# A change to a kernel

A Trainium2 kernel in raw Bass. Each change is traced through the code before it is run; then its result is given, and at the end why.

## The inputs

From the reference program:

~~~python
kernel_name = 'mk_audio_tower_d2_tok_audfeat768_r4_a84fa1'
~~~

The reference program's inputs, by name, type and shape:

~~~text
x: float32 [16, 256, 192]
L0_tok_w: float32 [192, 1]
L0_tok_b: float32 [1]
L0_attn_Wq: float32 [192, 192]
L0_attn_bq: float32 [192]
L0_attn_Wk: float32 [192, 192]
L0_attn_bk: float32 [192]
L0_attn_Wv: float32 [192, 192]
L0_attn_bv: float32 [192]
L0_attn_Wo: float32 [192, 192]
L0_attn_bo: float32 [192]
L0_attn_ws: float32 [16]
L0_attn_bs: float32 [1]
L0_ffn_W1: float32 [768, 192]
L0_ffn_b1: float32 [768]
L0_ffn_W2: float32 [192, 768]
L0_ffn_b2: float32 [192]
L0_ffn_s_gelu: float32 []
L0_ffn_s_out: float32 []
L1_attn_Wq: float32 [192, 192]
L1_attn_bq: float32 [192]
L1_attn_Wk: float32 [192, 192]
L1_attn_bk: float32 [192]
L1_attn_Wv: float32 [192, 192]
L1_attn_bv: float32 [192]
L1_attn_Wo: float32 [192, 192]
L1_attn_bo: float32 [192]
L1_ffn_W1: float32 [16, 192, 192]
L1_ffn_b1: float32 [16, 192]
L1_ffn_W2: float32 [16, 192, 192]
L1_ffn_b2: float32 [16, 192]
L1_ffn_Wg: float32 [16, 192]
L1_ffn_bg: float32 [16]
~~~

## The kernel

This version passes the check below. Parts that the changes do not touch are left out, as marked.

~~~python
from contextlib import ExitStack
import concourse.bass as bass
from concourse import mybir
F32 = mybir.dt.float32
BF16 = mybir.dt.bfloat16
I32 = mybir.dt.int32
U32 = mybir.dt.uint32
U8 = mybir.dt.uint8
ALU = mybir.AluOpType
ACT = mybir.ActivationFunctionType
AX = mybir.AxisListType
RMAX = bass.bass_isa.ReduceOp.max
B, N, D = 16, 256, 192
KEEP = int(round(N * 0.7))
TA = 128
TB = KEEP - TA
TILES = ((0, TA), (1, TB))
HEADS, HD = 12, 16
DA, DB = 128, D - 128
SLOTS = B + 2
# ... lines 21 to 25 left out
GROUPS = -(-UNITS // UG)
BODY = 2 * GROUPS
DVE_UNITS = 10
CHUNK = 4
CHUNKS = -(-GROUPS // CHUNK)
PT_COLS = GROUPS * 128
VC = HD + 1
# ... lines 33 to 36 left out
C2 = 1.4426950408889634
ROUNDS = HEADS // 4
PAIRS = HEADS // 2
EXPERTS = 16
XT = (B * KEEP + EXPERTS * 127) // 128
MAGIC = 1.5 * 2.0 ** 23
def build(nc, I, out):
    ctx = ExitStack()
    with ctx:
        def sb(name, shape, dt=F32):
            return ctx.enter_context(nc.sbuf_tensor(name, shape, dt))
        def ps(name):
            return ctx.enter_context(nc.psum_tensor(name, [128, 512], F32))
        def sem(name):
            return ctx.enter_context(nc.semaphore(name))
        resid = sb("resid", [128, SLOTS, 2, D])
        work = sb("work", [128, 12288])
# ... lines 54 to 58 left out
        pt_region = sb("pt_region", [128, 9216])
# ... lines 60 to 63 left out
        def carve(shape):
            size = 1
            for n in shape[1:]:
                size *= n
            a = shared[0:shape[0], carved[0]:carved[0] + size]
            carved[0] += size
            if len(shape) == 2:
                return a
            names = "abc"[:len(shape) - 1]
            dims = {c: n for c, n in zip(names[1:], shape[2:])}
            return a.rearrange(f"p ({' '.join(names)}) -> p {' '.join(names)}", **dims)
        ident = sb("ident", [128, 128])
        iota_keep = sb("iota_keep", [128, KEEP])
        earlier = carve([128, 2, N])
# ... lines 78 to 107 left out
        inv_sum = sb("inv_sum", [128, 2, HEADS])
        ctx_sb = sb("ctx_sb", [128, 2, D])
        ctxT = [sb("ctxTa", [DA, KEEP]), sb("ctxTb", [DB + 1, KEEP])]
# ... lines 111 to 125 left out
        fx = [[sb(f"fx{n}a", [DA, KEEP]), sb(f"fx{n}b", [DB, KEEP])] for n in range(2)]
        fnorm = [normed, sb("fnorm1", [128, 2, D])]
        gelu = [pt_region[:, n * HW:(n + 1) * HW] for n in range(2)]
        hq = [pt_region[:, 2 * HW + n * HW // 2:2 * HW + (n + 1) * HW // 2].bitcast(BF16) for n in range(2)]
        y_sb = sb("y_sb", [128, 2, D])
        psum = ctx.enter_context(nc.psum_tensor("psum", [128, 8 * 512], F32))
# ... lines 132 to 147 stand in the diff
        KE = 2 * B * EXPERTS
        wg = [sb("wga", [DA, EXPERTS]), sb("wgb", [DB + 1, EXPERTS])]
        carved[0] = 0
        gxT = [[carve([DA, KEEP]), carve([DB + 1, KEEP])] for n in range(2)]
        lower = carve([128, 128])
# ... lines 153 to 164 left out
        base = sb("base", [128, EXPERTS])
# ... lines 166 to 171 left out
        xs = [carve([128, D]) for n in range(2)]
        exT = [[carve([DA, 128]), carve([DB + 1, 128])] for n in range(2)]
        eh = [carve([128, D]) for n in range(2)]
        ehT = [[carve([DA, 128]), carve([DB + 1, 128])] for n in range(2)]
        ey = [carve([128, D]) for n in range(2)]
# ... lines 177 to 191 stand in the diff
        x_scale = sb("x_scale", [128, 1])
        x_inv = sb("x_inv", [128, 1])
        xq = [sb(f"xq{n}", [128, 2, D], BF16) for n in range(2)]
# ... lines 195 to 204 stand in the diff
        x_loaded = sem("x_loaded")
        small_loaded = sem("small_loaded")
        w0_loaded = sem("w0_loaded")
# ... lines 208 to 266 left out
        w1_loaded = sem("w1_loaded")
        w1_step = sem("w1_step")
        w1_ready = sem("w1_ready")
        qv_blank = sem("qv_blank")
        n3_step = sem("n3_step")
# ... lines 272 to 296 stand in the diff
        e_zeroed = sem("e_zeroed")
        e_loaded = sem("e_loaded")
        n4_ready = sem("n4_ready")
# ... lines 300 to 323 left out
        def parts(g, lo, hi):
            hi = min(hi, units(g))
# ... lines 326 to 334 left out
        def staged(eng, step, lags, count=B):
            ahead, behind = lags
            first = max(4, behind + behind % 2)
            last = count - ahead - (count - ahead) % 2
            for i in range(first):
                step(i, i % 2)
            with eng.Fori(first // 2, last // 2) as j:
                for par in range(2):
                    step(2 * j + par, par)
            for i in range(last, count + behind):
                step(i, i % 2)
        def real(b, count=B):
            return not isinstance(b, int) or 0 <= b < count
        def need(eng, sem, value):
            if not isinstance(value, int) or value > 0:
                eng.wait_ge(sem, value)
        @block.sync
        def _(sp):
            xv = I["x"].rearrange("b (t p) d -> p (b t) d", p=128)
            for n in range(4):
                sp.dma_start(x_all[:, 8 * n:8 * n + 8, :], xv[:, 8 * n:8 * n + 8, :]).then_inc(x_loaded, 16)
            sp.wait_ge(scoresT_ready, 1)
            sp.dma_start(scores_dram, tok_rowsT[:, :]).then_inc(scores_stored, 16)
            sp.wait_ge(scores_stored, 16)
            flat = scores_dram.rearrange("k p -> (k p)")
            for n in range(4):
                cols = slice(n * B * N // 4, (n + 1) * B * N // 4)
                sp.dma_start(score_rows[:, cols], flat[cols].partition_broadcast(128)).then_inc(rows_loaded, 16)
            for r, (lo, hi) in enumerate(((0, DA), (DA, D))):
                sp.dma_start(w1q[r][:, :], I["L0_ffn_W1T"][lo:hi, :]).then_inc(wf_loaded, 16)
            sp.dma_start(w2f[:, :, :], I["L0_ffn_W2T"].rearrange("(c p) d -> p c d", p=128)).then_inc(wf_loaded, 16)
            sp.dma_start(b1_col[:, :], I["L0_ffn_b1_cols"]).then_inc(wf_loaded, 16)
            sp.dma_start(b2_row[:, :], I["L0_ffn_b2"].partition_broadcast(128)).then_inc(wf_loaded, 16)
            sp.dma_start(s_gelu[:, :], I["L0_ffn_s_gelu"].partition_broadcast(128)).then_inc(wf_loaded, 16)
            sp.dma_start(s_out[:, :], I["L0_ffn_s_out"].partition_broadcast(128)).then_inc(wf_loaded, 16)
            for n, name in enumerate("qkv"):
# ... lines 371 to 381 stand in the diff
            sp.wait_ge(e_consts, 1)
            sp.dma_start(xs_dram.rearrange("(j p) d -> p j d", p=128),
                         zeros[:, :].unsqueeze(1).to_broadcast([128, XT, D])).then_inc(e_zeroed, 16)
            for r, (lo, hi) in enumerate(((0, DA), (DA, D))):
                sp.dma_start(wg[r][0:hi - lo, :], I["L1_ffn_WgT"][lo:hi, :]).then_inc(e_loaded, 16)
            sp.dma_start(wg[1][DB:DB + 1, :], I["L1_ffn_bg"].rearrange("(o d) -> o d", o=1)).then_inc(e_loaded, 16)
            sp.wait_ge(added1, 2 * B)
            for dst, wt, bias in ((ew1, "L1_ffn_W1T", "L1_ffn_b1"), (ew2, "L1_ffn_W2T", "L1_ffn_b2")):
                for r, (lo, hi) in enumerate(((0, DA), (DA, D))):
                    sp.dma_start(dst[r][0:hi - lo, :].rearrange("p (e h) -> p e h", h=D),
                                 I[wt][:, lo:hi, :].rearrange("e p h -> p e h")).then_inc(e_loaded, 16)
                sp.dma_start(dst[1][DB:DB + 1, :], I[bias].rearrange("(o e) d -> o (e d)", o=1)).then_inc(e_loaded, 16)
            sp.wait_ge(sent, 16 * 2 * B)
            def expert_step(i, par):
                if real(i, XT):
                    need(sp, exT_psum, i - 1)
                    sp.dma_start(xs[par][:, :], xs_dram[bass.ds(128 * i, 128), :]).then_inc(xs_loaded[par], 16)
                if real(i - 4, XT):
                    sp.wait_ge(ey_ready, i - 3)
                    sp.dma_start(ys_dram[bass.ds(128 * (i - 4), 128), :], ey[par][:, :]).then_inc(ys_stored[par], 16)
            staged(sp, expert_step, (0, 4), XT)
            for b in range(B):
                sp.wait_ge(summed, b + 1)
                for t, rows in TILES:
                    sp.dma_start(out[b, t * TA:t * TA + rows, :], resid[0:rows, b + 1, t, :]).then_inc(stored, 16)
            sp.wait_ge(stored, 16 * 2 * B)
        @block.gpsimd
        def _(pool):
# ... lines 410 to 415 left out
            chain(pool.affine_select(out=ident[:, :], in_=ident[:, :], compare_op=ALU.not_equal, fill=1.0,
                                     base=0, pattern=[[-1, 128]], channel_multiplier=1))
# ... lines 418 to 420 left out
            chain(pool.affine_select(out=earlier[:, :, :], in_=earlier[:, :, :], compare_op=ALU.is_gt, fill=0.0,
                                     base=0, pattern=[[128, 2], [-1, N]], channel_multiplier=1))
            chain(pool.memset(ws_place[:, :, :], 1.0))
            chain(pool.affine_select(out=ws_place[:, :, :], in_=ws_place[:, :, :], compare_op=ALU.is_ge, fill=0.0,
                                     base=0, pattern=[[8 * HD, 4], [-HD, 32]], channel_multiplier=1))
# ... lines 426 to 439 stand in the diff
                    for r in range(2):
                        pool.memset(w1parts[n][m][r][:, :], 0.0)
            pool.memset(mx3[:, :], 0.0).then_inc(w1_step, 1)
# ... lines 443 to 451 left out
                sums(pool, args[(par * GROUPS + g) % 2], k_sb[par], q_cols[par], g, DVE_UNITS, UG).then_inc(args_pool, 1)
            pool.wait_ge(picked, B + 2)
            with pool.Fori(0, B // 2) as i:
# ... lines 455 to 463 stand in the diff
                pool.wait_ge(w1_step, at[0])
            for n in range(3):
                for r, rows in enumerate((DA, DB)):
                    src = wsrc[n][r][:, :].rearrange("p (h d) -> p h d", d=HD)
                    rest = wrest[0:rows, :].rearrange("p (h d) -> p h d", d=HD)
                    for m in range(3):
                        part = w1parts[n][m][r][:, :].rearrange("p (h c) -> p h c", h=HEADS)[:, :, 0:HD]
                        chain1(pool.tensor_copy(part, src))
                        if m < 2:
                            chain1(pool.tensor_tensor(rest, src, part, ALU.subtract))
                            src = rest
            pool.sem_inc(w1_ready, 1)
            pool.wait_ge(args_pool, B * GROUPS)
# ... lines 477 to 491 stand in the diff
            pool.memset(valid[:, :], 1.0)
            pool.memset(carry[:, :, :], 1.0)
            pool.iota(iota_e[:, :], pattern=[[1, EXPERTS]], base=-EXPERTS, channel_multiplier=0,
                      allow_small_or_imprecise_dtypes=True)
            pool.iota(iota_t[:, :], pattern=[[1, XT]], base=0, channel_multiplier=0,
                      allow_small_or_imprecise_dtypes=True).then_inc(e_consts, 1)
            pool.wait_ge(e_consts, 2)
            pool.affine_select(out=lower[:, :], in_=lower[:, :], compare_op=ALU.is_gt, fill=0.0,
                               base=0, pattern=[[1, 128]], channel_multiplier=-1)
            pool.affine_select(out=valid[:, 1::2], in_=valid[:, 1::2], compare_op=ALU.is_ge, fill=0.0,
                               base=TB - 1, pattern=[[0, B]], channel_multiplier=-1)
# ... lines 503 to 523 left out
        def _(act):
            sd = small_loaded
            act.dma_start(tok_w[:, :], I["L0_tok_w"].rearrange("d o -> (d o)").partition_broadcast(128)).then_inc(sd, 16)
            act.dma_start(tok_b[:, :], I["L0_tok_b"].partition_broadcast(128)).then_inc(sd, 16)
            act.dma_start(bs_neg[:, :], I["L0_attn_bs"].partition_broadcast(128)).then_inc(sd, 16)
            for h in range(8):
                act.dma_start(ws_col[HD * h:HD * h + HD, :], I["L0_attn_ws"].rearrange("(d o) -> d o", o=1)).then_inc(sd, 16)
# ... lines 531 to 556 left out
            def exps(n, slot):
                act.wait_ge(smax_done, n + 1)
                act.wait_ge(turned, n + 1)
                act.activation(p_sb[slot][:, :], s_sb[slot][:, :], ACT.Exp, bias=s_min[slot][:, :],
                               scale=-1.0).then_inc(exp_done, 1)
            with act.Fori(0, B // 2) as i:
                for par in range(2):
                    for g in range(GROUPS):
                        n = i * BODY + par * GROUPS + g
                        slot = (par * GROUPS + g) % 2
# ... lines 567 to 570 left out
                        act.activation(tanhs[slot][:, 0:w], args[slot][:, 0:w], ACT.Tanh).then_inc(tanh_done, 1)
# ... lines 572 to 577 left out
            def ffn_step(i, par):
                if real(i + 1):
# ... lines 580 to 584 left out
                    act.activation(x[1][:, :], bank_pre[0:DB, KEEP:2 * KEEP], ACT.Copy).then_inc(f_xT_ready, 1)
                if real(i):
                    if not isinstance(i, int) or i >= 2:
                        act.wait_ge(hq_ready, i - 1)
                    for c in range(HT):
                        if c % 2 == 0:
                            act.wait_ge(h_psum, HT // 2 * i + c // 2 + 1)
                        ins = act.activation(gelu[par][:, c * KEEP:(c + 1) * KEEP],
                                             ffn_banks[par][c // 2][:, c % 2 * KEEP:(c % 2 + 1) * KEEP],
                                             ACT.Gelu, bias=b1_col[:, c:c + 1], scale=w_scale[:, 0:1])
                    ins.then_inc(gelu_done, 1)
            ffn_step(-1, 1)
            staged(act, ffn_step, (1, 0))
# ... lines 598 to 632 stand in the diff
            act.preload_act_table(ACT.Gelu)
            act.wait_ge(e_consts, 4)
            def gate_step(i, par):
                act.wait_ge(gxT_psum, i + 1)
                need(act, gate_psum, i - 1)
                act.activation(gxT[par][0][:, :], bank_k[par][:, 0:KEEP], ACT.Copy)
                act.activation(gxT[par][1][0:DB, :], bank_k[par][0:DB, KEEP:2 * KEEP], ACT.Copy).then_inc(gxT_ready, 1)
            staged(act, gate_step, (0, 0))
            def expert_step(i, par):
# ... lines 642 to 645 left out
                if real(i - 3, XT):
# ... lines 647 to 649 left out
                    act.activation(ey[1 - par][:, :], out_banks[1 - par][:, 0:D], ACT.Copy).then_inc(ey_ready, 1)
            staged(act, expert_step, (0, 5), XT)
        @block.vector
        def _(dve):
# ... lines 654 to 667 left out
            dve.tensor_scalar(tok_score[:, :], tok_score[:, :], tok_b[:, :], None, ALU.add).then_inc(scores_ready, 1)
            dve.wait_ge(consts, 1)
            dve.tensor_scalar(ws_place[:, :, :], ws_place[:, :, :], ws_col[:, :], -1.0, ALU.mult, ALU.mult).then_inc(ws_ready, 1)
# ... lines 671 to 696 left out
            def tile_stats(slot):
                for t, rows in TILES:
                    ins = dve.bn_stats(stats[0:rows, 2 * slot + t, :], resid[0:rows, slot, t, :])
                return ins
# ... lines 701 to 752 left out
            def turn_out(b, par, c):
                last = min(CHUNK * c + CHUNK, GROUPS) - 1
                cols = (last + 1 - CHUNK * c) * 128
# ... lines 756 to 789 left out
            def smax(b, par, g):
                n = b * GROUPS + g
                slot = (par * GROUPS + g) % 2
# ... lines 793 to 870 left out
            def ffn_step(i, par):
# ... lines 872 to 874 left out
                if real(i - 2):
# ... lines 876 to 896 left out
                    tile_stats(b + 1).then_inc(f_added, 1)
                if real(i - 1):
# ... lines 899 to 901 left out
                    dve.tensor_scalar(g, g, inv_gelu[:, :], -128.0, ALU.mult, ALU.max).then_inc(quant_step, 1)
                    dve.wait_ge(quant_step, 2 * b + 1)
                    dve.tensor_scalar(g, g, 127.0, MAGIC, ALU.min, ALU.add).then_inc(quant_step, 1)
# ... lines 905 to 907 left out
                    dve.tensor_scalar(q, g, MAGIC, None, ALU.subtract).then_inc(hq_ready, 1)
            ffn_norm(0, 0)
            ffn_norm(1, 1)
# ... lines 911 to 918 stand in the diff
                    ins = dve.tensor_scalar(xn3[0:rows, bass.ds(k - 2, 1), :].rearrange("p o d -> p (o d)"),
                                            resid[0:rows, b + 1, t, :],
                                            mean[0:rows, bass.ds(k, 1)], rstd[0:rows, bass.ds(k, 1)],
                                            ALU.subtract, ALU.mult)
# ... lines 923 to 930 left out
            dve.tensor_reduce(x_max[:, :], mx3[:, :], AX.X, ALU.max).then_inc(x_maxed, 1)
            dve.wait_ge(x_alled, 1)
            dve.tensor_scalar(x_scale[:, :], x_allmax[:, :], 1.0 / 127.0, 1e-8, ALU.mult, ALU.max).then_inc(x3_step, 1)
            dve.wait_ge(x3_step, 1)
            dve.reciprocal(x_inv[:, :], x_scale[:, :]).then_inc(x3_step, 1)
# ... lines 936 to 946 left out
            def xq_make(c, par):
                need(dve, xqT_psum, c - 1)
                for t, rows in TILES:
                    ins = dve.tensor_scalar(xq[par][0:rows, t, :],
                                            xn3[0:rows, bass.ds(2 * c + t, 1), :].rearrange("p o d -> p (o d)"),
                                            MAGIC, None, ALU.subtract)
                ins.then_inc(xq_ready, 1)
            def xqT_out(c, par):
                dve.wait_ge(xqT_psum, c + 1)
# ... lines 956 to 969 stand in the diff
                    ins = dve.scalar_tensor_tensor(
# ... lines 971 to 1036 stand in the diff
            logits, hot, work_a, work_b = gate
            dve.memset(logits, 0.0).then_inc(g_step, 1)
            dve.wait_ge(g_step, 1)
            def gate_step(i, par):
                if real(i):
# ... lines 1042 to 1119 left out
        def _(pe):
# ... lines 1121 to 1140 left out
            def turn_tokens(bank, src):
                for r, (lo, hi) in enumerate(((0, DA), (DA, D))):
                    for t, rows in TILES:
                        ins = pe.transpose(bank[0:hi - lo, r * KEEP + t * TA:r * KEEP + t * TA + rows],
                                           src[0:rows, t, lo:hi], ident[0:rows, 0:rows])
                return ins
            def product(out, lhs, rhs):
                pe.matmul(out, lhs[0], rhs[0], start=True, stop=False)
                return pe.matmul(out, lhs[1], rhs[1], start=False, stop=True)
# ... lines 1150 to 1169 left out
            def score_group(b, par, g):
                n = b * GROUPS + g
                slot = (par * GROUPS + g) % 2
# ... lines 1173 to 1241 left out
            def ffn_step(i, par):
                if real(i + 1):
# ... lines 1244 to 1246 left out
                    turn_tokens(bank_pre, fnorm[1 - par]).then_inc(f_xT_psum, 1)
# ... lines 1248 to 1256 left out
                if real(i - 1):
# ... lines 1258 to 1261 left out
                    for t, rows in TILES:
                        for c in range(HT):
                            ins = pe.matmul(bank_out[0:rows, t * D:(t + 1) * D],
                                            hq[1 - par][:, c * KEEP + t * TA:c * KEEP + t * TA + rows], w2q[:, c, :],
                                            start=(c == 0), stop=(c == HT - 1))
                    ins.then_inc(y_psum, 1)
            ffn_step(-1, 1)
# ... lines 1269 to 1374 stand in the diff
            staged(pe, attn1_step, (1, 1))
            pe.wait_ge(e_loaded, 16 * 9)
            def gate_step(i, par):
                if real(i):
                    pe.wait_ge(n4_ready, 2 * i + 2)
                    need(pe, gxT_ready, i - 1)
                    turn_tokens(bank_k[par], fnorm[par]).then_inc(gxT_psum, 1)
# ... lines 1382 to 1392 left out
            pe.matmul(bank_pt[1][:, 0:KE], ones[:, :], hot, start=True, stop=True).then_inc(prefix_psum, 1)
# ... lines 1394 to 1448 left out
~~~

## The check

Each version is built for the chip and then run in the instruction-level simulator with its race detector on. The run must end, and the outputs must be finite and agree with the reference within bounds. A version can fail by a data race, a semaphore race, a deadlock, NaN or inf, wrong values, a read of memory that it has not written, or a refusal by the build. The simulator fills memory that was never written with NaN and refuses most reads of bytes that still belong to an earlier tile.

## Change 1, to the kernel above

~~~diff
--- before.py
+++ after.py
@@ -132,16 +132,15 @@
         bank_k0, bank_k1, bank_s0, bank_s1, bank_pta, bank_ptb, bank_pre, bank_out = (
             psum[:, 512 * n:512 * n + 512] for n in range(8))
         bank_k, bank_s, bank_pt = [bank_k0, bank_k1], [bank_s0, bank_s1], [bank_pta, bank_ptb]
-        pair_banks = [psum[:, 1024 * n:1024 * n + 1024].rearrange("p (e c) -> p e c", e=2)[:, :, 0:2 * KEEP]
-                      .rearrange("p e (t s) -> p e t s", t=2) for n in range(2)]
+        round_banks = psum[:, 0:2048].rearrange("p (j c) -> p j c", j=4)[:, :, 0:2 * KEEP]
+        bank_z, bank_pre2 = bank_pta, bank_ptb
         xn3 = work[:, 0:2 * B * D].rearrange("p (k d) -> p k d", d=D)
-        y1 = [work[:, 2 * B * D + n * 4 * KEEP:2 * B * D + (n + 1) * 4 * KEEP] for n in range(2)]
-        p1 = [work[:, 2 * B * D + (n + 2) * 4 * KEEP:2 * B * D + (n + 3) * 4 * KEEP] for n in range(2)]
-        ctx1 = work[:, 2 * B * D + 16 * KEEP:2 * B * D + 19 * KEEP]
-        inv1 = work[:, 2 * B * D + 19 * KEEP:2 * B * D + 22 * KEEP]
-        ctxn = work[:, 2 * B * D + 22 * KEEP:2 * B * D + 25 * KEEP]
-        PT1 = HEADS * KEEP
-        pt1 = [[pt_region[:, (2 * n + m) * PT1:(2 * n + m + 1) * PT1] for m in range(2)] for n in range(2)]
+        RW = 4 * 2 * KEEP
+        y1 = [work[:, 2 * B * D + n * RW:2 * B * D + (n + 1) * RW] for n in range(2)]
+        spread = work[:, 2 * B * D + 2 * RW:2 * B * D + 2 * RW + 2 * ROUNDS * 128].rearrange(
+            "p (t r c) -> p t r c", t=2, r=ROUNDS)
+        pt1 = [pt_region[:, n * ROUNDS * RW:(n + 1) * ROUNDS * RW].rearrange("p (h s t) -> p h s t", s=2, t=KEEP)
+               for n in range(2)]
         ew1 = [work[:, 0:EXPERTS * D], work[0:DB + 1, EXPERTS * D:2 * EXPERTS * D]]
         ew2 = [work[:, 2 * EXPERTS * D:3 * EXPERTS * D], work[0:DB + 1, 3 * EXPERTS * D:4 * EXPERTS * D]]
         xn4 = pt_region[:, 0:2 * B * D].rearrange("p (k d) -> p k d", d=D)
@@ -177,15 +176,13 @@
         xs_dram = nc.dram_tensor("xs_dram", (XT * 128, D), F32, kind="Internal").ap()
         ys_dram = nc.dram_tensor("ys_dram", (XT * 128, D), F32, kind="Internal").ap()
         ident16 = sb("ident16", [128, 128], BF16)
-        pick_sum = sb("pick_sum", [128, 128])
         wsrc = [[sb(f"wsrc{n}a", [DA, D]), sb(f"wsrc{n}b", [DB, D])] for n in range(3)]
         wrest = sb("wrest", [128, D])
         w1parts = [[[sb(f"w1p{n}{m}{r}", [rows, HEADS * (32 if n < 2 else HD)], BF16) for r, rows in enumerate((DA, DB))]
                     for m in range(3)] for n in range(3)]
-        wo1 = sb("wo1", [128, ROUNDS, D])
+        wo1 = [sb("wo1a", [DA, D]), sb("wo1b", [DB + 1, D])]
         bqk1 = [sb(f"bqk1{n}", [128, ROUNDS]) for n in range(2)]
         bv1 = sb("bv1", [128, D])
-        bo1 = sb("bo1", [128, D])
         mx3 = sb("mx3", [128, 2 * B])
         x_max = sb("x_max", [128, 1])
         x_allmax = sb("x_allmax", [128, 1])
@@ -195,10 +192,8 @@
         xqT = [[sb(f"xqT{n}a", [DA, KEEP], BF16), sb(f"xqT{n}b", [DB, KEEP], BF16)] for n in range(2)]
         carved[0] = 0
         q1 = [carve([128, ROUNDS, 2 * TA]) for n in range(2)]
-        k1 = [carve([128, ROUNDS, KEEP]) for n in range(2)]
-        v1 = [carve([128, 2, HEADS, 32]) for n in range(2)]
-        pmax = [sb(f"pmax{n}", [128, 2, 2]) for n in range(2)]
-        pneg = [sb(f"pneg{n}", [128, 4]) for n in range(2)]
+        k1 = [carve([128, ROUNDS, 2 * TA]) for n in range(2)]
+        v1 = [carve([128, 2, HEADS, VC]) for n in range(2)]
         out_banks = [bank_pre, bank_out]
         ffn_banks = [[bank_k[0], bank_k[1], bank_s[0]], [bank_s[1], bank_pt[0], bank_pt[1]]]
         scores_dram = nc.dram_tensor("scores_dram", (2 * B, 128), F32, kind="Internal").ap()
@@ -272,25 +267,26 @@
         x_maxed = sem("x_maxed")
         x_alled = sem("x_alled")
         x3_step = sem("x3_step")
-        bo_added = sem("bo_added")
         xq_ready = sem("xq_ready")
         xqT_psum = sem("xqT_psum")
         xqT_ready = sem("xqT_ready")
         qkv_psum = sem("qkv_psum")
-        qkv_out = sem("qkv_out")
-        pair_scored = sem("pair_scored")
-        pair_maxed = sem("pair_maxed")
-        pair_neg = sem("pair_neg")
-        pair_scaled = sem("pair_scaled")
-        pair_clipped = sem("pair_clipped")
-        pair_powered = sem("pair_powered")
-        pair_turned = sem("pair_turned")
-        pair_pt = sem("pair_pt")
+        qk01_out = sem("qk01_out")
+        qk2_out = sem("qk2_out")
+        v1_out = sem("v1_out")
+        s_done = sem("s_done")
+        maxed = sem("maxed")
+        z_psum = sem("z_psum")
+        q_less = sem("q_less")
+        st_done = sem("st_done")
+        y1_ready = sem("y1_ready")
+        clipped = sem("clipped")
+        powered = sem("powered")
         ctx1_psum = sem("ctx1_psum")
-        ctx1_out = sem("ctx1_out")
-        sums_psum = sem("sums_psum")
-        sums_inv = sem("sums_inv")
-        ctxn_ready = sem("ctxn_ready")
+        ctx1_inv = sem("ctx1_inv")
+        ctx1_ready = sem("ctx1_ready")
+        ctx1T_psum = sem("ctx1T_psum")
+        ctx1T_ready = sem("ctx1T_ready")
         proj1_psum = sem("proj1_psum")
         added1 = sem("added1")
         e_consts = sem("e_consts")
@@ -371,11 +367,11 @@
                 for r, (lo, hi) in enumerate(((0, DA), (DA, D))):
                     sp.dma_start(wsrc[n][r][:, :], I[f"L1_attn_W{name}"][lo:hi, :]).then_inc(w1_loaded, 16)
             sp.dma_start(bv1[:, :], I["L1_attn_bv"].partition_broadcast(128)).then_inc(w1_loaded, 16)
-            sp.dma_start(bo1[:, :], I["L1_attn_bo"].partition_broadcast(128)).then_inc(w1_loaded, 16)
-            sp.wait_ge(w1_step, 3)
-            wo_src = I["L1_attn_Wo"].rearrange("(r j d) e -> j d r e", j=4, d=HD)
+            for r, (lo, hi) in enumerate(((0, DA), (DA, D))):
+                sp.dma_start(wo1[r][0:hi - lo, :], I["L1_attn_Wo"][lo:hi, :]).then_inc(w1_loaded, 16)
+            sp.dma_start(wo1[1][DB:DB + 1, :], I["L1_attn_bo"].rearrange("(o d) -> o d", o=1)).then_inc(w1_loaded, 16)
+            sp.wait_ge(w1_step, 6)
             for j in range(4):
-                sp.dma_start(wo1[32 * j:32 * j + HD, :, :], wo_src[j]).then_inc(w1_loaded, 16)
                 for n, name in enumerate("qk"):
                     sp.dma_start(bqk1[n][32 * j:32 * j + HD, :],
                                  I[f"L1_attn_b{name}_cols"][HD * j:HD * j + HD, :]).then_inc(w1_loaded, 16)
@@ -426,14 +422,12 @@
             pool.affine_select(out=ws_place[:, :, :], in_=ws_place[:, :, :], compare_op=ALU.is_ge, fill=0.0,
                                base=HD - 1, pattern=[[-8 * HD, 4], [HD, 32]],
                                channel_multiplier=-1).then_inc(consts, 1)
-            pool.memset(pick_sum[:, :], 0.0)
-            pool.memset(wo1[:, :, :], 0.0).then_inc(w1_step, 1)
             for n in range(2):
                 pool.memset(bqk1[n][:, :], 0.0).then_inc(w1_step, 1)
-            pool.wait_ge(w1_step, 3)
-            pool.affine_select(out=pick_sum[:, :].rearrange("p (j c) -> p j c", j=4),
-                               in_=pick_sum[:, :].rearrange("p (j c) -> p j c", j=4), compare_op=ALU.not_equal,
-                               fill=1.0, base=-HD, pattern=[[-32, 4], [0, 32]], channel_multiplier=1)
+            for j in range(4):
+                pool.wait_ge(w1_step, 2 + j)
+                pool.affine_select(out=bqk1[1][:, :], in_=bqk1[1][:, :], compare_op=ALU.not_equal, fill=-1.0,
+                                   base=-32 * j - HD, pattern=[[0, ROUNDS]], channel_multiplier=1).then_inc(w1_step, 1)
             pool.tensor_copy(ident16[:, :], ident[:, :])
             for n in range(2):
                 for m in range(3):
@@ -455,9 +449,9 @@
                 for par in range(2):
                     for g in range(GROUPS):
                         pool_sums(2 * i + par, par, g)
-            pool.wait_ge(w1_loaded, 16 * 20)
-            pool.wait_ge(w1_step, 4)
-            at = [4]
+            pool.wait_ge(w1_loaded, 16 * 18)
+            pool.wait_ge(w1_step, 7)
+            at = [7]
             def chain1(ins):
                 at[0] += 1
                 ins.then_inc(w1_step, 1)
@@ -477,15 +471,11 @@
             pool.wait_ge(resid_added, 2 * (B + 1))
             for n in range(2):
                 pool.memset(q1[n][:, :, :], 0.0)
-                pool.memset(v1[n][:, :, :, :], 0.0).then_inc(qv_blank, 1)
-            pool.wait_ge(qv_blank, 2)
-            for n in range(2):
-                pool.memset(v1[n][:, :, :, HD:HD + 1], 1.0).then_inc(qv_blank, 1)
+                pool.memset(k1[n][:, :, :], 0.0)
+                pool.memset(v1[n][:, :, :, :], 1.0)
+            pool.memset(spread[:, :, :, :], 0.0).then_inc(qv_blank, 1)
             pool.wait_ge(x_maxed, 1)
             pool.partition_all_reduce(x_allmax[:, :], x_max[:, :], 128, RMAX).then_inc(x_alled, 1)
-            for t, rows in TILES:
-                r = resid[0:rows, 1:B + 1, t, :]
-                pool.tensor_tensor(r, r, bo1[0:rows, :].unsqueeze(1).to_broadcast([rows, B, D]), ALU.add).then_inc(bo_added, 1)
             pool.wait_ge(added1, 2 * B)
             pool.memset(lower[:, :], 1.0)
             pool.memset(ones[:, :], 1.0)
@@ -598,35 +588,33 @@
             act.wait_ge(var_ready, 3)
             act.activation(std[:, :], var[:, :], ACT.Sqrt).then_inc(std_ready, 1)
             act.preload_act_table_set("exp_and_others")
+            def qk_out(c, par, kind):
+                act.wait_ge(qkv_psum, 4 * c + kind + 1)
+                bank = (bank_pre2, bank_pre)[kind]
+                for r in range(2):
+                    ins = act.activation((q1, k1)[kind][par][:, r, 0:KEEP], bank[:, r * KEEP:(r + 1) * KEEP],
+                                         ACT.Identity, bias=bqk1[kind][:, r:r + 1], scale=x_scale[:, :])
+                ins.then_inc(qk01_out, 1)
             def attn1_step(b, par):
-                for u in range(PAIRS):
-                    n, slot = PAIRS * b + u, u % 2
-                    m = n - 2
-                    if real(m, PAIRS * B):
-                        uu, pp = ((u - 2), par) if u >= 2 else (u - 2 + PAIRS, 1 - par)
-                        act.wait_ge(pair_turned, m + 1)
-                        cols = slice(2 * uu * KEEP, 2 * uu * KEEP + 2 * KEEP)
-                        act.activation(pt1[pp][0][:, cols], bank_pt[0][:, 0:2 * KEEP], ACT.Copy)
-                        act.activation(pt1[pp][1][0:TB, cols], bank_pt[1][0:TB, 0:2 * KEEP], ACT.Copy).then_inc(pair_pt, 1)
-                    if real(n, PAIRS * B):
-                        act.wait_ge(pair_neg, n + 1)
-                        need(act, pair_clipped, n - 1)
-                        for e in range(2):
-                            for t in range(2):
-                                c = 2 * e + t
-                                ins = act.activation(y1[slot][:, c * KEEP:(c + 1) * KEEP], pair_banks[slot][:, e, t, :],
-                                                     ACT.Identity, bias=pneg[slot][:, c:c + 1], scale=C2 * 2.0 ** 23)
-                        ins.then_inc(pair_scaled, 1)
-                    if u == 3 and real(b + 1):
-                        k_out(b + 1, 1 - par)
-            def k_out(c, par):
-                act.wait_ge(qkv_psum, 4 * c + 2)
-                for r in range(2):
-                    ins = act.activation(k1[par][:, r, :], bank_pre[:, r * KEEP:(r + 1) * KEEP],
-                                         ACT.Identity, bias=bqk1[1][:, r:r + 1], scale=x_scale[:, :])
-                ins.then_inc(qkv_out, 1)
+                for r in range(ROUNDS):
+                    n = ROUNDS * b + r
+                    slot = (par + r + 1) % 2
+                    if r == 1 and real(b + 1):
+                        qk_out(b + 1, 1 - par, 1)
+                    if r == 2 and real(b - 1):
+                        act.wait_ge(ctx1T_psum, b)
+                        act.activation(ctxT[0][:, :], bank_out[:, 0:KEEP], ACT.Copy)
+                        act.activation(ctxT[1][0:DB, :], bank_out[0:DB, KEEP:2 * KEEP], ACT.Copy).then_inc(ctx1T_ready, 1)
+                    if real(n - 1, ROUNDS * B):
+                        act.wait_ge(st_done, n)
+                        need(act, clipped, n - 2)
+                        act.activation(y1[slot].rearrange("p (j c) -> p j c", j=4), round_banks,
+                                       ACT.Relu, scale=-C2 * 2.0 ** 23).then_inc(y1_ready, 1)
+                    if r == 0 and real(b + 1):
+                        qk_out(b + 1, 1 - par, 0)
             act.wait_ge(x3_step, 2)
-            k_out(0, 0)
+            qk_out(0, 0, 0)
+            qk_out(0, 0, 1)
             staged(act, attn1_step, (1, 1))
             act.wait_ge(var_ready, 4)
             act.activation(std[:, :], var[:, :], ACT.Sqrt).then_inc(std_ready, 1)
@@ -911,8 +899,8 @@
             staged(dve, ffn_step, (2, 2))
             dve.wait_ge(f_added, 2 * B)
             finish_stats(3)
-            dve.wait_ge(w1_step, 4)
-            dve.wait_ge(qv_blank, 4)
+            dve.wait_ge(w1_step, 7)
+            dve.wait_ge(qv_blank, 1)
             with dve.Fori(0, B) as b:
                 for t, rows in TILES:
                     k = 2 * (b + 1) + t
@@ -956,14 +944,12 @@
                 b16 = bank_pre.bitcast(BF16)
                 dve.tensor_copy(xqT[par][0][:, :], b16[:, 0:KEEP])
                 dve.tensor_copy(xqT[par][1][:, :], b16[0:DB, 256:256 + KEEP]).then_inc(xqT_ready, 1)
-            def q_out(c, par, fill):
-                dve.wait_ge(qkv_psum, 4 * c + fill + 1)
-                for col in range(2):
-                    src = bank_pre[:, col * KEEP:(col + 1) * KEEP]
-                    kind, r = (0, col) if fill == 0 else (col, 2)
-                    dst = (q1 if kind == 0 else k1)[par][:, r, 0:KEEP]
-                    ins = dve.tensor_scalar(dst, src, x_scale[:, :], bqk1[kind][:, r:r + 1], ALU.mult, ALU.add)
-                ins.then_inc(qkv_out, 1)
+            def qk2_leave(c, par):
+                dve.wait_ge(qkv_psum, 4 * c + 3)
+                for kind in range(2):
+                    ins = dve.tensor_scalar((q1, k1)[kind][par][:, 2, 0:KEEP], bank_pre2[:, kind * KEEP:(kind + 1) * KEEP],
+                                            x_scale[:, :], bqk1[kind][:, 2:3], ALU.mult, ALU.add)
+                ins.then_inc(qk2_out, 1)
             def v_out(c, par):
                 dve.wait_ge(qkv_psum, 4 * c + 4)
                 for t, rows in TILES:
@@ -971,66 +957,63 @@
                         v1[par][0:rows, t, :, 0:HD],
                         bank_pre[0:rows, t * D:(t + 1) * D].rearrange("p (h d) -> p h d", d=HD), x_scale[0:rows, :],
                         bv1[0:rows, :].rearrange("p (h d) -> p h d", d=HD), ALU.mult, ALU.add)
-                ins.then_inc(qkv_out, 1)
-            def ctx1_part(b, lo, hi, k):
-                dve.wait_ge(ctx1_psum, 2 * b + k + 1)
-                dve.tensor_copy(ctx1[:, lo * KEEP:hi * KEEP], bank_out[:, 0:(hi - lo) * KEEP]).then_inc(ctx1_out, 1)
-            def ctx1_divide(b, lo, hi, k):
-                dve.wait_ge(sums_psum, 2 * b + k + 1)
-                dve.reciprocal(inv1[:, lo * KEEP:hi * KEEP], bank_out[:, 0:(hi - lo) * KEEP]).then_inc(sums_inv, 1)
-                dve.wait_ge(sums_inv, 2 * b + k + 1)
-                dve.tensor_tensor(ctxn[:, lo * KEEP:hi * KEEP], ctx1[:, lo * KEEP:hi * KEEP],
-                                  inv1[:, lo * KEEP:hi * KEEP], ALU.mult).then_inc(ctxn_ready, 1)
+                ins.then_inc(v1_out, 1)
+            def ctx1_divide(b):
+                dve.wait_ge(ctx1_psum, b + 1)
+                for t, rows in TILES:
+                    c = bank_out[0:rows, t * HEADS * VC:(t + 1) * HEADS * VC].rearrange("p (h v) -> p h v", v=VC)
+                    ins = dve.reciprocal(inv_sum[0:rows, t, :], c[:, :, HD])
+                ins.then_inc(ctx1_inv, 1)
+                dve.wait_ge(ctx1_inv, b + 1)
+                for t, rows in TILES:
+                    c = bank_out[0:rows, t * HEADS * VC:(t + 1) * HEADS * VC].rearrange("p (h v) -> p h v", v=VC)
+                    ins = dve.tensor_tensor(ctx_sb[0:rows, t, :].rearrange("p (h d) -> p h d", d=HD), c[:, :, 0:HD],
+                                            inv_sum[0:rows, t, :].unsqueeze(2).to_broadcast([rows, HEADS, HD]), ALU.mult)
+                ins.then_inc(ctx1_ready, 1)
             def attn1_step(b, par):
-                for u in range(PAIRS):
-                    n, slot = PAIRS * b + u, u % 2
-                    if real(n, PAIRS * B):
-                        dve.wait_ge(pair_scored, n + 1)
-                        need(dve, pair_scaled, n - 1)
-                        dve.tensor_reduce(pmax[slot][:, :, :], pair_banks[slot], AX.X, ALU.max).then_inc(pair_maxed, 1)
-                        dve.wait_ge(pair_maxed, n + 1)
-                        dve.tensor_scalar(pneg[slot][:, :], pmax[slot][:, :, :].rearrange("p e t -> p (e t)"),
-                                          -C2 * 2.0 ** 23, None, ALU.mult).then_inc(pair_neg, 1)
-                    if real(n - 1, PAIRS * B):
-                        other = p1[1 - slot].bitcast(I32)
-                        dve.wait_ge(pair_scaled, n)
-                        need(dve, pair_turned, n - 2)
-                        dve.tensor_scalar(other, y1[1 - slot], -1.0, -126.0 * 2.0 ** 23, ALU.min, ALU.max).then_inc(pair_clipped, 1)
-                        dve.wait_ge(pair_clipped, n)
-                        dve.tensor_scalar(other, other, -(1 << 30), None, ALU.bitwise_xor).then_inc(pair_powered, 1)
-                    if u == 0 and real(b - 1):
-                        ctx1_part(b - 1, 0, 2, 0)
-                    if u == 1 and real(b - 1):
-                        ctx1_divide(b - 1, 0, 2, 0)
-                    if u == 2 and real(b - 1):
-                        ctx1_part(b - 1, 2, 3, 1)
-                    if u == 3 and real(b - 1):
-                        ctx1_divide(b - 1, 2, 3, 1)
-                    if u == 4 and real(b - 1):
-                        dve.wait_ge(proj1_psum, b)
+                for r in range(ROUNDS):
+                    n = ROUNDS * b + r
+                    if r == 0 and real(b - 2):
+                        dve.wait_ge(proj1_psum, b - 1)
                         for t, rows in TILES:
-                            r = resid[0:rows, b, t, :]
-                            ins = dve.tensor_tensor(r, r, bank_out[0:rows, t * D:(t + 1) * D], ALU.add)
+                            x = resid[0:rows, b - 1, t, :]
+                            ins = dve.tensor_tensor(x, x, bank_out[0:rows, t * D:(t + 1) * D], ALU.add)
                         ins.then_inc(added1, 1)
-                        dve.wait_ge(added1, 2 * b - 1)
-                        tile_stats(b).then_inc(added1, 1)
-                    if not real(b + 1):
-                        continue
-                    if u == 0:
-                        xq_make(b + 1, 1 - par)
-                    if u == 1:
+                    if real(n, ROUNDS * B):
+                        dve.wait_ge(s_done, n + 1)
+                        need(dve, z_psum, n - 2)
+                        dve.tensor_reduce(spread[:, :, r, HD::32].rearrange("p t j -> p j t"),
+                                          round_banks.rearrange("p j (t s) -> p j t s", t=2), AX.X, ALU.max).then_inc(maxed, 1)
+                    if r == 0 and real(b + 1):
                         xqT_out(b + 1, 1 - par)
-                    if u in (2, 4):
-                        q_out(b + 1, 1 - par, u - 2)
-                    if u == 5:
+                    if r == 1 and real(b - 2):
+                        dve.wait_ge(added1, 2 * b - 3)
+                        tile_stats(b - 1).then_inc(added1, 1)
+                    if real(n - 2, ROUNDS * B):
+                        rr, pp = ((r + 1) % 3, par if r == 2 else 1 - par)
+                        p = pt1[pp][:, 4 * rr:4 * rr + 4, :, :].rearrange("p h s t -> p (h s t)").bitcast(I32)
+                        dve.wait_ge(y1_ready, n - 1)
+                        dve.tensor_scalar(p, y1[(par + r) % 2], 126.0 * 2.0 ** 23, None, ALU.min).then_inc(clipped, 1)
+                        dve.wait_ge(clipped, n - 1)
+                        dve.tensor_scalar(p, p, (1 << 30) - 1, None, ALU.bitwise_xor).then_inc(powered, 1)
+                    if real(n, ROUNDS * B):
+                        dve.wait_ge(z_psum, n + 1)
+                        q = q1[par][:, r, 0:KEEP]
+                        dve.tensor_tensor(q, q, bank_z[:, 0:KEEP], ALU.add).then_inc(q_less, 1)
+                    if r == 1 and real(b + 1):
+                        qk2_leave(b + 1, 1 - par)
+                    if r == 1 and real(b - 1):
+                        ctx1_divide(b - 1)
+                    if r == 2 and real(b + 1):
                         v_out(b + 1, 1 - par)
+                    if r == 2 and real(b + 2):
+                        xq_make(b + 2, par)
             xq_make(0, 0)
             xqT_out(0, 0)
-            q_out(0, 0, 0)
-            q_out(0, 0, 2)
+            qk2_leave(0, 0)
             v_out(0, 0)
-            dve.wait_ge(bo_added, 2)
-            staged(dve, attn1_step, (1, 1))
+            xq_make(1, 1)
+            staged(dve, attn1_step, (2, 2))
             dve.wait_ge(added1, 2 * B)
             finish_stats(4)
             dve.wait_ge(e_consts, 4)
@@ -1269,106 +1252,108 @@
             staged(pe, ffn_step, (1, 1))
             def xq_turn(c, par):
                 pe.wait_ge(xq_ready, c + 1)
-                need(pe, qkv_out, 4 * c)
+                need(pe, v1_out, c)
                 b16 = bank_pre.bitcast(BF16)
                 for r, (lo, hi) in enumerate(((0, DA), (DA, D))):
                     for t, rows in TILES:
                         ins = pe.transpose(b16[0:hi - lo, r * 256 + t * TA:r * 256 + t * TA + rows],
                                            xq[par][0:rows, t, lo:hi], ident16[0:rows, 0:rows])
                 ins.then_inc(xqT_psum, 1)
-            def split_product(pairs):
-                out, terms = pairs
+            def split_product(out, terms):
                 for n, (lhs, rhs) in enumerate(terms):
                     ins = pe.matmul(out, lhs, rhs, start=(n == 0), stop=(n == len(terms) - 1))
                 return ins
             def qkv_mm(c, par, fill):
                 if fill == 0:
                     pe.wait_ge(xqT_ready, c + 1)
-                else:
-                    pe.wait_ge(qkv_out, 4 * c + fill)
+                    need(pe, qk2_out, c)
+                if fill == 2:
+                    pe.wait_ge(qk01_out, 2 * c + 1)
+                if fill == 3:
+                    pe.wait_ge(qk01_out, 2 * c + 2)
                 x = xqT[par]
+                bank = (bank_pre2, bank_pre)[fill % 2]
                 if fill < 3:
                     for col in range(2):
                         kind, r = ((0, col), (1, col), (col, 2))[fill]
-                        ins = split_product((bank_pre[:, col * KEEP:(col + 1) * KEEP],
-                                             [(w1parts[kind][m][h][:, 128 * r:128 * r + 128], x[h][:, :])
-                                              for m in range(3) for h in range(2)]))
+                        ins = split_product(bank[:, col * KEEP:(col + 1) * KEEP],
+                                            [(w1parts[kind][m][h][:, 128 * r:128 * r + 128], x[h][:, :])
+                                             for m in range(3) for h in range(2)])
                 else:
                     for t, rows in TILES:
-                        ins = split_product((bank_pre[0:rows, t * D:(t + 1) * D],
-                                             [(x[h][:, t * TA:t * TA + rows], w1parts[2][m][h][:, :])
-                                              for m in range(3) for h in range(2)]))
+                        ins = split_product(bank[0:rows, t * D:(t + 1) * D],
+                                            [(x[h][:, t * TA:t * TA + rows], w1parts[2][m][h][:, :])
+                                             for m in range(3) for h in range(2)])
                 ins.then_inc(qkv_psum, 1)
-            def context1(b, par, r, col):
-                for s, srows in TILES:
+            def context1(b, par, r):
+                pe.wait_ge(powered, ROUNDS * b + r + 1)
+                for h in range(4 * r, 4 * r + 4):
+                    for t, rows in TILES:
+                        o = bank_out[0:rows, t * HEADS * VC + h * VC:t * HEADS * VC + (h + 1) * VC]
+                        for s, srows in TILES:
+                            ins = pe.matmul(o, pt1[par][0:srows, h, s, t * TA:t * TA + rows],
+                                            v1[par][0:srows, s, h, :], start=(s == 0), stop=(s == 1))
+                return ins
+            def round_scores(par, r, lhs, rhs):
+                for t in range(2):
                     for j in range(4):
-                        h = 4 * r + j
-                        ins = pe.matmul(bank_out[32 * j:32 * j + 32, col * KEEP:(col + 1) * KEEP],
-                                        v1[par][0:srows, s, h, :], pt1[par][s][0:srows, h * KEEP:(h + 1) * KEEP],
-                                        start=(s == 0), stop=(s == 1))
+                        ins = pe.matmul(round_banks[:, j, t * KEEP:(t + 1) * KEEP],
+                                        lhs[par][32 * j:32 * j + 32, r, t * TA:(t + 1) * TA],
+                                        rhs[par][32 * j:32 * j + 32, r, 0:KEEP], start=True, stop=True)
                 return ins
-            def spread_sums(b, lo, hi, k):
-                pe.wait_ge(ctx1_out, 2 * b + k + 1)
-                pe.matmul(bank_out[:, 0:(hi - lo) * KEEP], pick_sum[:, :], ctx1[:, lo * KEEP:hi * KEEP],
-                          start=True, stop=True).then_inc(sums_psum, 1)
             def attn1_step(b, par):
-                for u in range(PAIRS):
-                    n, slot = PAIRS * b + u, u % 2
-                    if real(n, PAIRS * B):
-                        if u == 0:
-                            pe.wait_ge(qkv_out, 4 * b + 3)
-                        need(pe, pair_scaled, n - 1)
-                        for t in range(2):
-                            for e in range(2):
-                                r, j = (2 * u + e) // 4, (2 * u + e) % 4
-                                ins = pe.matmul(pair_banks[slot][:, e, t, :],
-                                                q1[par][32 * j:32 * j + 32, r, t * TA:(t + 1) * TA],
-                                                k1[par][32 * j:32 * j + 32, r, :], start=True, stop=True)
-                        ins.then_inc(pair_scored, 1)
-                    m = n - 2
-                    if real(m, PAIRS * B):
-                        pe.wait_ge(pair_powered, m + 1)
-                        need(pe, pair_pt, m)
-                        p = p1[slot].rearrange("p (e t s) -> p e t s", e=2, t=2)
-                        for e in range(2):
-                            for s, srows in TILES:
-                                for t, rows in TILES:
-                                    c = e * KEEP + t * TA
-                                    ins = pe.transpose(bank_pt[s][0:srows, c:c + rows],
-                                                       p[0:rows, e, t, s * TA:s * TA + srows], ident[0:rows, 0:rows])
-                        ins.then_inc(pair_turned, 1)
-                    if real(b - 1):
-                        if u == 0:
-                            pe.wait_ge(pair_pt, PAIRS * (b - 1) + 4)
-                            context1(b - 1, 1 - par, 1, 1).then_inc(ctx1_psum, 1)
-                        if u == 1:
-                            spread_sums(b - 1, 0, 2, 0)
-                        if u == 2:
-                            pe.wait_ge(pair_pt, PAIRS * b)
-                            pe.wait_ge(ctxn_ready, 2 * b - 1)
-                            context1(b - 1, 1 - par, 2, 0).then_inc(ctx1_psum, 1)
-                        if u == 3:
-                            spread_sums(b - 1, 2, 3, 1)
-                        if u == 4:
-                            pe.wait_ge(ctxn_ready, 2 * b)
-                            for t, rows in TILES:
-                                for r in range(ROUNDS):
-                                    ins = pe.matmul(bank_out[0:rows, t * D:(t + 1) * D],
-                                                    ctxn[:, r * KEEP + t * TA:r * KEEP + t * TA + rows], wo1[:, r, :],
-                                                    start=(r == 0), stop=(r == ROUNDS - 1))
-                            ins.then_inc(proj1_psum, 1)
-                    if u == 5 and real(b):
-                        need(pe, added1, 2 * b)
-                        pe.wait_ge(qkv_out, 4 * b + 4)
-                        pe.wait_ge(pair_pt, PAIRS * b + 2)
-                        context1(b, par, 0, 0)
-                    if real(b + 1):
-                        if u == 1:
+                for r in range(ROUNDS):
+                    n = ROUNDS * b + r
+                    if real(n, ROUNDS * B):
+                        if r == 0:
+                            pe.wait_ge(qk01_out, 2 * b + 2)
+                        if r == 2:
+                            pe.wait_ge(qk2_out, b + 1)
+                        need(pe, y1_ready, n - 1)
+                        round_scores(par, r, q1, k1).then_inc(s_done, 1)
+                    if r == 0:
+                        if real(b + 1):
                             xq_turn(b + 1, 1 - par)
-                        if u >= 2:
-                            qkv_mm(b + 1, 1 - par, u - 2)
+                        if real(b - 1):
+                            need(pe, added1, 2 * b - 3)
+                            context1(b - 1, 1 - par, 0)
+                    if r == 1:
+                        if real(b - 1):
+                            context1(b - 1, 1 - par, 1)
+                        if real(b + 1):
+                            qkv_mm(b + 1, 1 - par, 1)
+                    if r == 2:
+                        if real(b + 1):
+                            qkv_mm(b + 1, 1 - par, 3)
+                        if real(b - 1):
+                            pe.wait_ge(ctx1_ready, b)
+                            turn_tokens(bank_out, ctx_sb).then_inc(ctx1T_psum, 1)
+                    if real(n, ROUNDS * B):
+                        pe.wait_ge(maxed, n + 1)
+                        need(pe, q_less, n)
+                        for t, rows in TILES:
+                            ins = pe.transpose(bank_z[:, t * TA:t * TA + rows], spread[0:rows, t, r, :],
+                                               ident[0:rows, 0:rows])
+                        ins.then_inc(z_psum, 1)
+                    if real(n - 1, ROUNDS * B):
+                        pe.wait_ge(q_less, n)
+                        need(pe, y1_ready, n - 1)
+                        round_scores(par if r else 1 - par, (r - 1) % 3, k1, q1).then_inc(st_done, 1)
+                    if r == 0 and real(b + 1):
+                        qkv_mm(b + 1, 1 - par, 0)
+                    if r == 1:
+                        if real(b + 1):
+                            qkv_mm(b + 1, 1 - par, 2)
+                        if real(b - 1):
+                            context1(b - 1, 1 - par, 2).then_inc(ctx1_psum, 1)
+                    if r == 2 and real(b - 1):
+                        pe.wait_ge(ctx1T_ready, b)
+                        for t, rows in TILES:
+                            ins = product(bank_out[0:rows, t * D:(t + 1) * D],
+                                          [x[:, t * TA:t * TA + rows] for x in ctxT], [w[:, :] for w in wo1])
+                        ins.then_inc(proj1_psum, 1)
             pe.wait_ge(w1_ready, 1)
-            pe.wait_ge(w1_loaded, 16 * 20)
+            pe.wait_ge(w1_loaded, 16 * 18)
             xq_turn(0, 0)
             for fill in range(4):
                 qkv_mm(0, 0, fill)
~~~

### Trace

1. Hunks in order.
   - Views: `round_banks` (PSUM banks 0-3), `bank_z`/`bank_pre2` (banks 4, 5), `RW`, `y1`, `spread` in `work`, `pt1` in `pt_region`.
   - Tensors: `pick_sum` and `bo1` go; `wo1` becomes a pair.
   - Carves: `k1` widens to 256 columns, `v1` becomes VC wide, `pmax`/`pneg` go.
   - Semaphores: the pair set is replaced by the round set.
   - sync: new `wo1` loads, wait `w1_step` 6.
   - gpsimd: `bqk1` selects, counts 18 and 7, blanking of `k1` and `spread`; the `bo1` add goes.
   - scalar: `qk_out`, ctxT copies, Relu.
   - vector: new leave/divide/step code, lags (2, 2), waits 7 and 1.
   - tensor: scores, z transpose, transposed scores, contexts, projection.

2. Sizes. KEEP = 179, RW = 1432. In `work`: 6144 + 2864 = 9008, and 768 more for `spread` gives 9776, under 12288. `pt1`: 2·3·1432 = 8592, under 9216. Carves: 2·(768+768+408) = 3888 against 4146 before. Separate tensors shrink.

3. Setup counts. Two `bqk1` memsets bring `w1_step` to 2. The selects wait 2, 3, 4, 5 and bring it to 6; mx3 makes 7. `sp.wait_ge(w1_step, 6)` precedes the bias loads, which touch rows 32j..32j+15, so -1 survives at row 32j+16. `chain1` starts at 7. DMA count: 6 + 1 + 2 + 1 + 8 = 18, equal to both waits.

4. Does the blanking hit live bytes? It follows `resid_added` 2·(B+1), possibly during the layer 0 FFN. Old blanking already covered shared 0:1536 and 2610:4146; new bytes are 1536:2610 and work 9008:9776. The declarations of `w1q`, `w2f` and the earlier owners of `work` are left out, so this cannot be tested further. Nothing printed places a live FFN tensor there.

5. Arithmetic. K row 32j+16 has zero weights and bias -1; q row 32j+16 starts at 0, so raw scores are unchanged. `spread[:, :, r, HD::32]` gives indices 16, 48, 80, 112: four heads. The reduce input is p j t s, output p j t. Transposing `spread` places head j's max in bank_z row 32j+16 and zeros elsewhere. After `q += bank_z`, k·q = s - max. Relu with `-C2 * 2.0 ** 23` gives y ≥ 0. Before, -y xor 0xC0000000; now y xor 0x3FFFFFFF: both map zero distance to 0x3FFFFFFF. The clip 0x3F000000 ends at 0x00FFFFFF, a normal number.

6. Is `(1 << 30) - 1` safe as an immediate? It is not representable in fp32, while the old -(1<<30) was. Rounded, it would be 2^30 and every weight would grow with distance. The Trainium skill (DVE scalar operands) states that in bit-vector mode an immediate is a raw 32-bit pattern, which carries it exactly. How the builder encodes a Python integer is not printed; a residual risk.

7. Padding. Q and k columns 179..255 stay zero, so the t=1 tile's rows 51..127 give finite scores. The z transpose reads 51 rows, contexts read `srows`. Every PSUM byte of `round_banks` read is written by 8 matmuls. Row tile j always writes bank j, so different row tiles never share a bank.

8. PSUM accumulation. Each head and t finishes s=0, s=1 before another `start=True` in bank_out, so cleared bits harm no open group. Columns reach 2·204 = 408, transposes 358, projection 384. V1 column 16 is 1.0 from the memset and `v_out` writes only 0:HD, so column HD holds the sum.

9. qkv banks. Fill 0/2 use bank 5, 1/3 bank 6. Fill 0 waits `xqT_ready` c+1 and `qk2_out` c; fill 2 `qk01_out` 2c+1; fill 3 2c+2; the next turn `v1_out` c. Fill 1 follows fill 0's wait on `xqT_ready`, which closes bank_pre's read. Consumers wait 4c+1, +2, +3, +4, matching issue order 0, 1, 2, 3.

10. Slots. Scalar handles m = n-1: slot (par+r+1)%2 = m%2. Vector handles m = n-2: (par+r)%2 = m%2; r=0,1,2 give rr = 1,2,0, and only r=2 uses par. Scalar's `clipped` n-2 covers m-2. `z_psum` n-2 covers z(n-3), the last read of that spread round.

11. round_banks. Scores(n) need `y1_ready` n-1, so the transposed scores of n-2 were read. They then need `maxed` n+1 before st(n-1) overwrites. Scores(n+1) need `y1_ready` n. `q_less` n precedes st(n-1), and precedes z(n)'s overwrite of bank_z.

12. Cross-batch reuse. `qk2_leave(b+1)` overwrites round 2 of batch b-1: Vector has passed `y1_ready` 3b, so st(3b-1) ended. Scalar's `qk_out` kind 0 follows `st_done` 3b. `v_out` follows `ctx1_psum` b. `pt1` for batch b at r=2 also follows `ctx1_psum` b, past batch b-2's reads. `xq_make(b+2)` needs `xqT_psum` b+1, batch b's turn.

13. bank_out. Contexts of b-1 wait `added1` 2b-3, exactly the add of b-2. Then `ctx1_psum` b, `ctx1_ready` b, transposes, `ctx1T_ready` b, projection, `proj1_psum` b. Vector at step b, r=0 waits b-1. The reciprocal is followed by a wait on `ctx1_inv`, needed for same-engine data. Row DB of `ctxT[1]` is not written here; its layer 0 fill is left out, and its shape fits the bias row.

14. Deadlock, b=0: the prologue supplies batch 0's outputs and xq 1. Scores(0), maxed 1, z, q_less 1; the xq turn of batch 1 has `xq_ready` 2 and `v1_out` 1. Middle, b=5: scores(15) need `y1_ready` 14, from Scalar step 4, r=2, whose `ctx1T_psum` 4 comes before st in Tensor order. At r=1, context round 1 waits powered 14 from Vector r=0; context round 2 waits 15, produced before Vector waits z_psum 17. `ctx1_divide` comes after `qk2_leave`, matching Tensor's fill 2 then context. At r=2, fill 3 and the turn have their inputs. No cycle.

15. Tail. Tensor and Scalar end at b=16: st(47) needs `q_less` 48, given. Vector's lags (2, 2) unroll 0..3, loop 4..13, then 14..17. At b=16 it powers 46 and 47; at b=17 it adds batch 15 and brings `added1` to 32. In the loop b+2 is at most 15.

16. Later users of `work`, `shared` and `pt_region` follow `added1` 32 or Vector order, after all reads. Relu, Identity and Copy sit in the exp set: the skill page on ScalarE names relu, copy and identity in every set. Free dimensions of the reduce are three; multi-bank reads by Scalar and Vector stay in PSUM's rules.

17. No fault is found in printed lines. The riskiest new access is the transposed scores overwriting `round_banks` while Vector may still be reducing them, closed by `pe.wait_ge(maxed, n + 1)`. The residual doubts are the xor immediate (F) and the early spread blanking (B). The forecast is a pass.

Verdict before the run: it passes the check (chance of passing: 82 in 100).

### Result

The version passed the check.

## Why change 1 passed

A near version failed with a data race:

~~~text
PsumBankConflict: PSUM bank conflict (core 0): PE WRITE(psum) and the earlier Activation READ(psum) both use PSUM bank 0, partitions 0-31, and nothing orders them: the earlier instruction is Activation instruction #879 and engine PE is only synchronized with Activation instructions through #878.
Prior Instruction I-1474 : ACT Activation wait:S[clipped]>=45 out=[dt.float32@work_set+6144:[[12288, 128], [1, 1432]]] in=[dt.float32@psum_set:[[4096, 128], [512, 4], [1, 358]], 0, -12102203.161561485, 0] func=ActivationFunctionType.Relu  update:S[y1_ready]++1
[cut]
~~~

From that version to this one:

~~~diff
--- before.py
+++ after.py
@@ -1338,4 +1338,5 @@
                     if real(n - 1, ROUNDS * B):
                         pe.wait_ge(q_less, n)
+                        need(pe, y1_ready, n - 1)
                         round_scores(par if r else 1 - par, (r - 1) % 3, k1, q1).then_inc(st_done, 1)
                     if r == 0 and real(b + 1):
~~~

The easiest place to break is the tail of the `round_banks` rotation. For n up to 47, `need(pe, y1_ready, n - 1)` before `round_scores(par, r, q1, k1)` makes Scalar finish reading the transposed scores of round n-2 before the banks are rewritten. At b=16, r=0, n is 48: `real(n, ROUNDS * B)` is false, so that wait and the one on `maxed` are skipped, yet `real(n - 1, ROUNDS * B)` still issues the transposed scores of round 47. The line `need(pe, y1_ready, n - 1)` beside `pe.wait_ge(q_less, n)` then asks for 47, which is Scalar's read of round 46.

The near version lacks exactly that line. Its message shows the Relu with `wait:S[clipped]>=45`. Since the code waits `clipped` n-2, that is n=47, the read of round 46, whose increment is `y1_ready` 47. PE was synchronized one Activation instruction short of it. The PE write is not named; it is likely the transposed scores of round 47. `q_less` 48 does not help: Vector had by then waited only for `y1_ready` 46. The rule that unordered PE and Activation accesses may not share a bank in one 32-partition quadrant comes from the message (bank 0, partitions 0-31), and the Trainium skill's PSUM page agrees.

The trace in hindsight. The forecast was right, but the deciding guard was not named. Step 11 built the chain on the waits of scores(n), which closes n up to 47. Step 15 reached the tail and gave only "st(47) needs `q_less` 48, given", without asking who had read the banks. Step 17 ranked the `maxed` wait as the closing line; it orders Vector's reduction, whereas the near version broke on Scalar's read.

The result settles for the simulator the xor immediate of step 6. It also settles the early blanking doubt of step 4 and the layer 0 fill of row DB in step 13, both of which rested on left-out lines. For the chip these remain not run.

To carry over. In a software-pipelined PSUM rotation, run the drain trips by hand: when a guard sits inside one stage's `real(...)` block, check that a later stage that still writes the bank after that block is skipped has its own wait on the last reader.
